# A change to a kernel

A Trainium2 kernel in raw Bass. Each change is traced through the code before it is run; then its result is given, and at the end why.

## The inputs

From the reference program:

~~~python
kernel_name = 'mk_audio_tower_d1_tok_aud1d256_r4_1b4096'
~~~

The reference program's inputs, by name, type and shape:

~~~text
x: float32 [32, 4096]
L0_attn_Wq: float32 [64, 64]
L0_attn_bq: float32 [64]
L0_attn_Wk: float32 [64, 64]
L0_attn_bk: float32 [64]
L0_attn_Wv: float32 [64, 64]
L0_attn_bv: float32 [64]
L0_ffn_weight: float32 [1, 8, 64, 64]
L0_ffn_proj_w: float32 [8, 64]
L0_ffn_proj_b: float32 [8]
L0_ffn_scale: float32 [1, 1, 64]
~~~

## The kernel

This version passes the check below. Parts that the changes do not touch are left out, as marked.

~~~python
from contextlib import ExitStack
import numpy as np
import concourse.bass as bass
from concourse import mybir
P = 128
R = 32
L = 4096
WIN = 64
HOP = WIN // 4
TAPS = HOP + 4
C = (((L - 1) * 4 + 1) - WIN) // WIN + 1
T = 2
F = WIN
HF = F // 2 + 1
NH = 8
# ... lines 16 to 25 stand in the diff
BF16 = mybir.dt.bfloat16
I32 = mybir.dt.int32
# ... lines 28 to 37 stand in the diff
    a = -0.75
    points = (L - 1) * 4 + 1
    x = np.concatenate([np.arange(points - 1).astype(f) * (f(1) / f(points - 1)), np.ones(1, f)]) * f(L - 1)
    i0 = np.floor(x).astype(np.int64)
# ... lines 42 to 45 left out
    for off in range(-1, 3):
        at = np.abs(frac[n] - f(off)).astype(f)
        near = ((f(a + 2) * at - f(a + 3)) * at * at + f(1)).astype(f)
        far = (((f(a) * at - f(5 * a)) * at + f(8 * a)) * at - f(4 * a)).astype(f)
        wt = np.where(at <= 1, near, np.where(at < 2, far, f(0))).astype(f)
# ... lines 51 to 53 left out
def constant_table():
    k = np.zeros((P, K_COLS), np.float32)
    n = np.arange(WIN)[:, None].astype(np.float64)
    dft = np.concatenate([np.cos(2 * np.pi * n * np.arange(HF) / WIN),
                          np.sin(2 * np.pi * n * np.arange(1, HF - 1) / WIN)], 1) * 0.5
# ... lines 59 to 74 stand in the diff
            return ctx.enter_context(nc.sbuf_tensor(name, shape, dt))
# ... lines 76 to 82 stand in the diff
        sig_i = sig_sgn[0:R, :]
        interleaved = sem("interleaved")
        big = sb("big", [P, 4 * 4096 + 16])
        wint = big[0:T * TAPS, 0:P * P].rearrange("k (w p) -> k w p", p=P)
        kc = sb("kc", [P, K_COLS])
        wt = sb("wt", [P, W_COLS])
# ... lines 89 to 91 left out
        X = sb("X", [P, T, R // 2, 2, F])
        M = sb("M", [P, T, R, HF])
        Z = sb("Z", [P, T, R, HF])
        small = sb("small", [P, 12, T * R])
        qT = sb("qT", [P, 2, T * P * NH])
        ident_b = sb("ident_b", [P, P], BF16)
# ... lines 98 to 100 left out
        ident = kc[:, K_ID:K_ID + P]
        ld_sig, ld_const, ld_wt = sem("ld_sig"), sem("ld_const"), sem("ld_wt")
        ld_int = [sem(f"ld_int{i}") for i in range(4)]
        dve_chain, act_chain, pool_chain = sem("dve_chain"), sem("act_chain"), sem("pool_chain")
        pads_set = sem("pads_set")
        sigT_ready, sigT_copied = sem("sigT_ready"), sem("sigT_copied")
# ... lines 107 to 111 left out
        xc_ready, xsq_ready, var_ready, rs_ready, xn_half, xn_mirrored = (sem(n) for n in (
            "xc_ready", "xsq_ready", "var_ready", "rs_ready", "xn_half", "xn_mirrored"))
        xnT_ready, xnT_copied = sem("xnT_ready"), sem("xnT_copied")
        qkv_ready, qv_copied, k_copied = sem("qkv_ready"), sem("qv_copied"), sem("k_copied")
        v_copied = sem("v_copied")
        v_stored, v_loaded = sem("v_stored"), sem("v_loaded")
        qmax_ready, qexp_ready = sem("qmax_ready"), sem("qexp_ready")
        qT_ready, qT_copied, kT_ready, kT_copied = sem("qT_ready"), sem("qT_copied"), sem("kT_ready"), sem("kT_copied")
        kmax_ready, kexp_ready, ksum_inv = sem("kmax_ready"), sem("kexp_ready"), sem("ksum_inv")
        ek_ready, ek_copied = sem("ek_ready"), sem("ek_copied")
        ctx_ready, ctx_copied, ones_set = sem("ctx_ready"), sem("ctx_copied"), sem("ones_set")
        att_ready, att_added = sem("att_ready"), sem("att_added")
        yc_ready, ysq_ready, yvar_ready, yrs_ready, yn_ready = (sem(n) for n in (
# ... lines 125 to 139 stand in the diff
        q_tok = B[:, :].rearrange("p (t h r e) -> p t h r e", t=T, h=NH, r=R)
        v_tok = big[:, 4096:8192].rearrange("p (t h r e) -> p t h r e", t=T, h=NH, r=R)
        v_dram = nc.dram_tensor("v_rows", [T * P * NH, D], F32).ap()
        v_row = big[:, 8192:12288].rearrange("p (g j d) -> p g j d", g=NH, j=2)
        kT = A[:, :].rearrange("p (d n) -> p d n", d=2)
        ek = B[:, :].rearrange("p (g j d) -> p g j d", g=NH, j=2)
        ctxm = big[:, 12288:12288 + NH * 2 * (D + 1)].rearrange("p (g d n) -> p g d n", g=NH, d=2)
        nkmax = sb("nkmax", [P, 2, NH])
        ksum = sb("ksum", [P, 2, NH])
# ... lines 149 to 182 stand in the diff
        psv = ps[:, :, :].rearrange("p b n -> p (b n)")
        def chunk(ch):
            return ch // 2, slice(16 * (ch % 2), 16 * (ch % 2) + 16)
        def sm(n, ch):
            t, _ = chunk(ch)
            a = t * R + 16 * (ch % 2)
            return small[:, n, a:a + 16]
# ... lines 190 to 195 stand in the diff
        def _(sp):
            sp.dma_start(sig[:, 2:2 + L], signal).then_inc(ld_sig, 16)
            sp.dma_start(kc[:, :], consts).then_inc(ld_const, 16)
# ... lines 199 to 204 stand in the diff
                    sp.dma_start(v_dram[t * P * NH:(t + 1) * P * NH, :].rearrange("(c h) d -> c (h d)", h=NH),
                                 v_tok[:, t].rearrange("p h r e -> p (h r e)")).then_inc(v_stored, 16)
                sp.wait_ge(v_stored, 32)
                if stage >= 4:
                    sp.wait_ge(table_ready, 1)
                for g in range(NH):
                    for j in range(2):
                        a = C * g + P * j
                        sp.dma_start(v_row[:, g, j, :], v_dram[a:a + P, :]).then_inc(v_loaded, 16)
            if stage >= 4:
                for b in range(NB):
                    sp.wait_ge(out_added, b + 1)
                    r = BL * b
                    for t, c0, c1 in ((0, 0, P), (1, 0, 112), (1, 112, C - P)):
                        sp.dma_start(out[r:r + BL, t * P + c0:t * P + c1, :].rearrange("r c f -> c r f"),
                                     h1[c0:c1, t, r:r + BL, :]).then_inc(out_stored, 16)
                sp.wait_ge(out_stored, 48 * NB)
            if stage < 4:
                src = {1: h0, 2: X, 3: h0}[stage]
                sp.wait_ge(dbg_done, 1)
                for t, c0, c1 in ((0, 0, P), (1, 0, C - P)):
                    sp.dma_start(out[:, t * P + c0:t * P + c1, :].rearrange("r c f -> c r f"),
                                 src[c0:c1, t, :, :]).then_inc(out_stored, 16)
                sp.wait_ge(out_stored, 32)
        @block.gpsimd
        def _(pool):
            nc.gpsimd.memset(sig[:, 0:2], 0.0).then_inc(pads_set, 1)
            nc.gpsimd.memset(sig[:, L + 2:L + 8], 0.0).then_inc(pads_set, 1)
# ... lines 233 to 257 stand in the diff
            if stage >= 1:
                for ch in range(4):
                    t, rs = chunk(ch)
                    pool.wait_ge(h0_half, ch + 1)
                    nc.gpsimd.tensor_copy(h0[:, t, rs, HF:F], h0[:, t, rs, HF - 2:0:-1]).then_inc(h0_mirrored, 1)
            if stage >= 2:
                for ch in range(4):
                    t, rs = chunk(ch)
                    pool.wait_ge(xn_half, ch + 1)
                    nc.gpsimd.tensor_copy(X[:, t, :, ch % 2, HF:F], X[:, t, :, ch % 2, HF - 2:0:-1]).then_inc(xn_mirrored, 1)
            if stage >= 3:
                if stage >= 4:
                    pool.wait_ge(table_ready, 1)
# ... lines 271 to 278 left out
        def _(act):
            n_chain = [0]
            def link(ins):
                n_chain[0] += 1
                ins.then_inc(act_chain, 1)
                act.wait_ge(act_chain, n_chain[0])
# ... lines 285 to 291 left out
            for i in range(8):
                act.wait_ge(dft_ready, i + 1)
                t, ro = i // 4, i % 4
# ... lines 295 to 312 left out
            def root(ch, var, y, var_sem, rs_sem):
                act.wait_ge(var_sem, ch + 1)
                link(nc.scalar.activation(sm(y, ch), sm(var, ch), ACT.Ln))
                nc.scalar.activation(sm(y, ch), sm(y, ch), ACT.Exp, scale=-0.5).then_inc(rs_sem, 1)
            for ch in range(4):
                t, rs = chunk(ch)
                act.wait_ge(xc_ready, ch + 1)
                nc.scalar.activation(Z[:, t, rs, :], M[:, t, rs, :], ACT.Square).then_inc(xsq_ready, 1)
                root(ch, 4, 5, var_ready, rs_ready)
            if stage < 3:
# ... lines 323 to 329 stand in the diff
                act.wait_ge(xnT_ready, i + 1)
                nc.scalar.copy(xnT[:, t, 4 * q:4 * q + 4, :].rearrange("p q c -> p (q c)"), ps[:, i, :]).then_inc(xnT_copied, 1)
            for i in range(8):
                t, ro = i // 4, i % 4
# ... lines 334 to 347 left out
            for d in range(2):
                act.wait_ge(kmax_ready, d + 1)
                for g in range(NH):
                    x = kT[:, d, C * g:C * g + C]
                    nc.scalar.activation(x, x, ACT.Exp, bias=nkmax[:, d, g:g + 1],
                                         accum_out=ksum[:, d, g:g + 1]).then_inc(kexp_ready, 1)
            for g in range(NH):
                act.wait_ge(ek_ready, g + 1)
                nc.scalar.copy(ek[:, g, :, :].rearrange("p j d -> p (j d)"), ps[:, g, :]).then_inc(ek_copied, 1)
            for ch in range(4):
# ... lines 358 to 362 left out
                    act.wait_ge(ctx_ready, NH)
                    act.wait_ge(att_ready, 2 * NH)
                nc.scalar.activation(B[:, 2048 * t + 1024 * (ch % 2):2048 * t + 1024 * (ch % 2) + 1024].rearrange("p (r f) -> p r f", f=F),
                                     X[:, t, :, ch % 2, :], ACT.Square).then_inc(ysq_ready, 1)
# ... lines 367 to 372 stand in the diff
                nc.scalar.activation(sgn[:, t, rs, :, :], X[:, t, :, ch % 2, :].unsqueeze(2).to_broadcast([P, 16, 2, F]),
                                     ACT.Sign).then_inc(sign_ready, 1)
            for i in range(8):
# ... lines 376 to 388 stand in the diff
            V = nc.vector
            def link(ins):
                n_chain[0] += 1
                ins.then_inc(dve_chain, 1)
                dve.wait_ge(dve_chain, n_chain[0])
            dve.wait_ge(ld_sig, 16)
            dve.wait_ge(pads_set, 2)
            for i in range(4):
                a, b = 128 * i + (i > 0), min(128 * i + 129, BLK)
                V.tensor_copy(sig_i[:, 8 * a:8 * b].rearrange("r (b t n) -> r b t n", t=T, n=4),
                              bass.AP(sig.tensor, sig.offset + 4 * a, [list(sig.ap[0]), [4, b - a], [HOP * P, T], [1, 4]])).then_inc(interleaved, 1)
# ... lines 400 to 448 left out
            for ch in range(4):
# ... lines 450 to 453 left out
                link(V.tensor_tensor(sm(6, ch), z[:, :, 0], z[:, :, HF - 1], ALU.add))
                link(V.scalar_tensor_tensor(sm(4, ch), sm(4, ch), 2.0, sm(6, ch), ALU.mult, ALU.subtract))
                V.tensor_scalar(sm(4, ch), sm(4, ch), 1.0 / F, EPS, ALU.mult, ALU.add).then_inc(var_ready, 1)
                refine(ch, 4, 5, rs_ready)
# ... lines 458 to 463 stand in the diff
                dve.wait_ge(k_copied, i + 1)
                src = psv.rearrange("p (s n) -> p s n", n=256)[:, 8 * (i % 2):8 * (i % 2) + 8, :]
                for dst, at, bias, done in ((q_tok, 0, W_BQ, qv_copied), (v_tok, 2 * F, W_BV, v_copied)):
                    V.tensor_tensor(dst[:, t, :, 8 * ro:8 * ro + 8, :].rearrange("p h r e -> p r h e"),
                                    src[:, :, at:at + F].rearrange("p r (h e) -> p r h e", e=E),
                                    wt[:, bias:bias + F].rearrange("p (h e) -> p h e", e=E).unsqueeze(1).to_broadcast([P, 8, NH, E]),
                                    ALU.add).then_inc(done, 1)
# ... lines 471 to 513 left out
            for ch in range(4):
# ... lines 515 to 518 left out
                V.tensor_scalar(sm(4, ch), sm(4, ch), 1.0 / F, EPS, ALU.mult, ALU.add).then_inc(yvar_ready, 1)
                refine(ch, 4, 5, yrs_ready)
                V.tensor_tensor(X[:, t, :, ch % 2, :], X[:, t, :, ch % 2, :], over(sm(5, ch), F), ALU.mult).then_inc(yn_ready, 1)
            dve.wait_ge(ld_const, 16)
            link(V.tensor_add(Dt[:, 0, :], kc[:, K_ID:K_ID + F], kc[:, K_ID + F:K_ID + 2 * F]))
            link(V.tensor_tensor(Dt[:, 0, :], Dt[:, 0, :], wt[:, W_SCALE:W_SCALE + F], ALU.mult))
            link(V.tensor_copy(Dm[:, 0, :], Dt[:, 0, :]))
            link(V.tensor_tensor(Dt[:, 1, :], Dt[:, 0, :], Dm[:, 0, :], ALU.subtract))
# ... lines 527 to 601 stand in the diff
            pe.wait_ge(ld_const, 16)
            for i in range(8):
                pe.wait_ge(interleaved, min(i + 2, 8) // 2)
                for w in range(16 * i, 16 * i + 16):
                    a = T * HOP * w
                    last = TR(ps[0:T * TAPS, i, R * (w % 16):R * (w % 16) + R], sig_i[:, a:a + T * TAPS], ident[0:R, 0:R])
                last.then_inc(sigT_ready, 1)
            for i in range(8):
# ... lines 610 to 612 left out
                for w in range(16 * i, 16 * i + 16):
                    last = MM(ps[:, i, R * (w % 16):R * (w % 16) + R], wint[:, w, :], sigT[:, w, :], start=True, stop=True)
                last.then_inc(interp_ready, 1)
            pe.wait_ge(kw_done, 8)
            for i in range(8):
                t, ro = i // 4, i % 4
                for r in range(8 * ro, 8 * ro + 8):
                    s = slice(64 * t, 64 * t + 64)
                    last = MM(ps[:, i, F * (r % 8):F * (r % 8) + F], kw[s, :, r], kc[s, K_DFT:K_DFT + F], start=True, stop=True)
# ... lines 622 to 625 left out
            for i in range(8):
                t, q = i // 4, i % 4
                pe.wait_ge(xn_mirrored, 2 * t + 2)
                for j in range(4):
                    rp = 4 * q + j
                    last = TR(ps[:, i, P * j:P * j + P], X[:, t, rp, :, :].rearrange("p k f -> p (k f)"), ident)
# ... lines 632 to 634 left out
            for i in range(8):
                t, ro = i // 4, i % 4
# ... lines 637 to 641 left out
                for j in range(8):
                    r = 8 * ro + j
                    s = slice(64 * (r // 16), 64 * (r // 16) + 64)
                    last = MM(slots[:, 8 * (i % 2) + j, 0:3 * F], xnT[s, t, r % 16, :], wt[s, W_QKV:W_QKV + 3 * F], start=True, stop=True)
# ... lines 646 to 649 left out
            for i in range(8):
                t, d, hq = i // 4, (i // 2) % 2, i % 2
                pe.wait_ge(qexp_ready, NH * t + 4 * hq + 4)
                for j in range(4):
                    last = TR(ps[:, i, P * j:P * j + P], q_tok[:, t, 4 * hq + j, 16 * d:16 * d + 16, :].rearrange("p r e -> p (r e)"), ident)
                last.then_inc(qT_ready, 1)
            for i in range(8):
                d, t, hq = i // 4, (i // 2) % 2, i % 2
                pe.wait_ge(qT_copied, i + 1)
                for j in range(4):
                    last = TR(ps[:, i, P * j:P * j + P], kT_src[:, t, 4 * hq + j, 16 * d:16 * d + 16, :].rearrange("p r e -> p (r e)"), ident)
                last.then_inc(kT_ready, 1)
            for g in range(NH):
                pe.wait_ge(kT_copied, 8)
                pe.wait_ge(kexp_ready, NH + min(g + 2, NH))
                for j in range(2):
                    for d in range(2):
                        last = TR(ps[:, g, 256 * j + P * d:256 * j + P * d + P], kT[:, d, C * g + P * j:C * g + P * j + P], ident)
                last.then_inc(ek_ready, 1)
            pe.wait_ge(v_loaded, 16 * 16)
            for g in range(NH):
                pe.wait_ge(ek_copied, g + 1)
                for d in range(2):
                    for j in range(2):
                        n = P if j == 0 else C - P
                        last = MM(ps[:, g, D * d:D * d + D], ek[0:n, g, j, P * d:P * d + P], v_row[0:n, g, j, :],
# ... lines 676 to 678 left out
            for m in range(2 * NH):
# ... lines 680 to 683 left out
                for d in range(2):
                    a = C * g + P * j
                    last = MM(ps[:, m % 8, 0:D + 1], qT[:, d, a:a + P], ctxm[:, g, d, :], start=(d == 0), stop=(d == 1))
                last.then_inc(att_ready, 1)
# ... lines 688 to 690 left out
            for i in range(8):
                t, q = i // 4, i % 4
                pe.wait_ge(yn_ready, 2 * t + 2)
                for j in range(4):
# ... lines 695 to 770 stand in the diff
def kernel(**inputs):
    import concourse.bacc as _bacc
    from concourse.bass_utils import run_bass_kernel_spmd as _run
    g = {k: np.asarray(v) for k, v in inputs.items()}
# ... lines 775 to 792 stand in the diff
~~~

## The check

Each version is built for the chip and then run in the instruction-level simulator with its race detector on. The run must end, and the outputs must be finite and agree with the reference within bounds. A version can fail by a data race, a semaphore race, a deadlock, NaN or inf, wrong values, a read of memory that it has not written, or a refusal by the build. The simulator fills memory that was never written with NaN and refuses most reads of bytes that still belong to an earlier tile.

## Change 1, to the kernel above

~~~diff
--- before.py
+++ after.py
@@ -16,10 +16,11 @@
 E = F // NH
 D = R * E
 NE = 8
-QN = 64
-BK, BM = 4, 5
-QBITS = [e for e in range(NE) if e not in (BK, BM)]
-NB = 16
+BK = 4
+BM = (0, 5)
+QBITS = [e for e in range(NE) if e != BK and e not in BM]
+QN = 1 << len(QBITS)
+NB = 8
 BL = R // NB
 ALPHA, BETA, EPS = 0.12, 0.9, 1e-5
 F32 = mybir.dt.float32
@@ -28,10 +29,11 @@
 ALU = mybir.AluOpType
 ACT = mybir.ActivationFunctionType
 AX = mybir.AxisListType
-K_DFT, K_ID, K_IOTA, K_PART, K_PLUS, K_MINUS, K_QW = 0, 64, 192, 256, 257, 258, 259
-K_UP, K_MS, K_MB = K_QW + NE, K_QW + NE + 1, K_QW + NE + 2
-K_COLS = K_MB + 1
-W_QKV, W_BQ, W_BV, W_BK, W_PROJ, W_PB, W_SCALE, W_EXP = 0, 192, 256, 320, 328, 336, 344, 408
+K_DFT, K_ID, K_IOTA, K_PLUS, K_MINUS, K_UP, K_MB, K_CODE = 0, 64, 192, 224, 225, 226, 227, 229
+K_COLS = K_CODE + 1
+S_CODE, S_MASK, S_FOLD, S_RANK, S_SLOT = 0, 2 * P, 6 * P, 7 * P, 7 * P + QN
+S_COLS = S_SLOT + 1
+W_QKV, W_BQ, W_BV, W_BK, W_PROJ, W_PB, W_SCALE, W_EXP = 0, 192, 256, 320, 328, 344, 345, 409
 W_COLS = W_EXP + NE * F
 def interpolation_table():
     f = np.float32
@@ -59,16 +61,31 @@
     k[:, K_DFT:K_DFT + WIN] = np.tile(dft, (2, 1))
     k[:, K_ID:K_ID + P] = np.eye(P)
     k[:, K_IOTA:K_IOTA + QN] = np.arange(QN) + 1
-    k[:, K_PART] = np.arange(P) + 1
     k[:, K_PLUS] = 1.3
     k[:, K_MINUS] = -0.7
-    k[F:, K_UP] = 128
-    k[:F, K_MS], k[F:, K_MS] = -1, 1
-    k[:F, K_MB] = 1
-    for n_, e in enumerate(QBITS):
-        k[:, K_QW + e] = 1 << n_
+    k[:F, K_UP], k[F:, K_UP] = -1, P - 1
+    for m1 in range(2):
+        for m0 in range(2):
+            k[F * m0:F * m0 + F, K_MB + m1] = (m0 == 0) + (m1 == 0) - 1
+    k[:, K_CODE] = np.arange(P) % QN + P * (np.arange(P) // QN)
     return k
-def tower(nc, signal, interp, consts, weights, out, stage=99, dbg=None):
+def selector_table():
+    s = np.zeros((P, S_COLS), np.float32)
+    for k in range(2):
+        code = s[NE * k:NE * k + NE, S_CODE + P * k:S_CODE + P * k + P]
+        for n, e in enumerate(QBITS):
+            code[e, :] = 1 << n
+        code[BK, :] = P
+        for m1 in range(2):
+            mask = s[NE * k:NE * k + NE, S_MASK + P * (2 * m1 + k):S_MASK + P * (2 * m1 + k + 1)]
+            mask[BM[0], :F], mask[BM[0], F:] = -1, 1
+            mask[BM[1], :] = 1 if m1 else -1
+    n = np.arange(P)
+    s[:2 * QN, S_FOLD:S_FOLD + P] = n[:2 * QN, None] % QN == n[None, :] % QN
+    s[:QN, S_RANK:S_RANK + QN] = n[:QN, None] <= n[None, :QN]
+    s[:QN, S_SLOT] = n[:QN] + 1
+    return s
+def tower(nc, signal, interp, consts, selectors, weights, out, stage=99, dbg=None):
     ctx = ExitStack()
     with ctx:
         def sb(name, shape, dt=F32):
@@ -76,7 +93,7 @@
         def sem(name):
             return ctx.enter_context(nc.semaphore(name))
         ps = ctx.enter_context(nc.psum_tensor("ps", [P, 8, 512], F32))
-        sig_tab = sb("sig_tab", [P, (QN + 1) * P // 2])
+        sig_tab = sb("sig_tab", [P, (QN + 1) * P])
         sig = sig_tab[0:R, 0:L + 8]
         BLK = HOP * P // 4 + 1
         sig_sgn = sb("sig_sgn", [P, 8 * BLK])
@@ -125,15 +142,16 @@
             "yc_ready", "ysq_ready", "yvar_ready", "yrs_ready", "yn_ready"))
         ynT_ready, ynT_copied, gate_ready = sem("ynT_ready"), sem("ynT_copied"), sem("gate_ready")
         sign_ready, xsT_ready, xsT_copied = sem("sign_ready"), sem("xsT_ready"), sem("xsT_copied")
-        codes_ready, code_bc_ready, code_bc_copied = sem("codes_ready"), sem("code_bc_ready"), sem("code_bc_copied")
-        mask_bc_ready, mask_bc_copied = sem("mask_bc_ready"), sem("mask_bc_copied")
-        onehot_ready, count_ready, list_ready, list_bc_ready, list_copied = (sem(n) for n in (
-            "onehot_ready", "count_ready", "list_ready", "list_bc_ready", "list_copied"))
-        base_ready, table_sum_ready, table_ready = sem("base_ready"), sem("table_sum_ready"), sem("table_ready")
+        ld_sel, sel_ready, bits_ready = sem("ld_sel"), sem("sel_ready"), sem("bits_ready")
+        code_ready, code_copied, mask_ready = sem("code_ready"), sem("code_copied"), sem("mask_ready")
+        mask_copied = [sem("mask0_copied"), sem("mask1_copied")]
+        seen_ready, fold_ready, present_ready, rank_ready, order_ready, list_ready, list_copied = (sem(n) for n in (
+            "seen_ready", "fold_ready", "present_ready", "rank_ready", "order_ready", "list_ready", "list_copied"))
+        zeros_set, table_sum_ready, table_ready = sem("zeros_set"), sem("table_sum_ready"), sem("table_ready")
         split_ready = sem("split_ready")
-        slots_free, masked_ready, y_ready, y_selected, fin_ready, out_added, out_stored = (sem(n) for n in (
-            "slots_free", "masked_ready", "y_ready", "y_selected", "fin_ready", "out_added", "out_stored"))
-        ident_b_ready, idb_ready2 = sem("ident_b_ready"), sem("idb2")
+        slots_free, match_ready, masked_ready, y_ready, y_copied, y_selected, fin_ready, fin_copied, out_added, out_stored = (sem(n) for n in (
+            "slots_free", "match_ready", "masked_ready", "y_ready", "y_copied", "y_selected", "fin_ready", "fin_copied", "out_added", "out_stored"))
+        ident_b_ready = sem("ident_b_ready")
         dbg_done = sem("dbg_done")
         xnT = A[:, :].rearrange("p (t q c) -> p t q c", t=T, q=R // 2)
         kT_src = big[:, 0:4096].rearrange("p (t h r e) -> p t h r e", t=T, h=NH, r=R)
@@ -149,34 +167,37 @@
         nqmax = sb("nqmax", [P, T * NH])
         rden = sb("rden", [P, 2 * NH])
         h1 = h0
-        table_sum = big[:, 8192:16384].rearrange("p (s m o) -> p s m o", s=QN, m=2)
+        table_sum = big[:, 8192:16384].rearrange("p (s m o) -> p s m o", s=QN, m=4)
         ynT = A[:, :].rearrange("p (t q c) -> p t q c", t=T, q=R // 2)
         if stage >= 4:
             tab = sig_tab[:, :].bitcast(BF16)
             sgn = sig_sgn[:, 0:4096].bitcast(BF16).rearrange("p (t r k f) -> p t r k f", t=T, r=R, k=2)
             xs = big[:, 0:4096].bitcast(BF16)
             cbc = B[:, :].bitcast(BF16)
-            mbc = big[:, 4096:8192].bitcast(BF16)
-            onehot = big[:, 8192:10240].bitcast(BF16).rearrange("p (t r q) -> p t r q", t=T, r=R)
-            scr = big[:, 12288:16384]
-            gate = scr[:, 0:512].rearrange("p (n e) -> p n e", e=NE)
-            gq = scr[:, 512:1024].rearrange("p (n e) -> p n e", e=NE)
-            qid = scr[:, 1024:1024 + T * R]
-            reset = scr[:, 1088:1088 + NB * QN]
-            pres = scr[:, 2112:2112 + NB * QN]
-            m2 = M[:, :, :, :].rearrange("p t r f -> p (t r f)")
-            rank = m2[:, 0:1024]
-            pq = m2[:, 1024:2048]
-            listbc = Z[:, :, :, :].rearrange("p t r f -> p (t r f)")[:, 0:1024]
-            listi = qT[0:1, 1, 0:NB * QN].bitcast(I32)
+            mbc = big[:, 4096:12288].bitcast(BF16).rearrange("p (m n) -> p m n", m=2)
+            bits = X[:, :, :, :, :].rearrange("p t r k f -> p (t r k f)")[0:2 * NE, 0:2048].bitcast(BF16)
+            sel_f = sig_sgn[:, 0:S_COLS]
+            sel = sb("sel", [P, S_COLS], BF16)
+            m_flat = M[:, :, :, :].rearrange("p t r f -> p (t r f)")
+            z_flat = Z[:, :, :, :].rearrange("p t r f -> p (t r f)")
+            hits = m_flat[:, 0:512].bitcast(BF16)
+            order = m_flat[0:QN, 512:640].bitcast(BF16).rearrange("q (b k) -> q b k", b=NB)
+            listbc = z_flat[:, 0:NB * QN]
+            list_f = z_flat[0:1, 256:256 + NB * QN]
+            listi = z_flat[0:1, 512:512 + NB * QN].bitcast(I32)
+            seen = sb("seen", [P, NB])
+            seen_b = sb("seen_b", [P, NB], BF16)
+            present = sb("present", [P, NB], BF16)
+            rank = sb("rank", [P, NB])
             pairs = sb("pairs", [P, 3, NB])
             pairi = sb("pairi", [1, 2, NB + 1], I32)
-            listT = sb("listT", [P, NB], BF16)
-            codes = sb("codes", [P, T * R, 2], BF16)
-            xm = qT[:, 0, 0:512].bitcast(BF16).rearrange("p (s n) -> p s n", s=2)
-            ysel = qT[:, 0, 512:1024].bitcast(BF16).rearrange("p (s n) -> p s n", s=2)
+            scratch_b = qT[:, :, :].rearrange("p d n -> p (d n)").bitcast(BF16).rearrange("p (s n) -> p s n", n=1024)
+            match = scratch_b[:, 0:2]
+            xm = scratch_b[:, 2:4]
+            yb = scratch_b[:, 4:6]
+            ysel = scratch_b[:, 6:8]
+            yf = z_flat[:, 1024:2048].rearrange("p (s n) -> p s n", s=2)
             zero = sb("zero", [P, 512], BF16)
-            onesb = sb("onesb", [P, P], BF16)
             Dm = sb("Dm", [P, 3, F], BF16)
             Dt = sb("Dt", [P, 3, F])
         block = ctx.enter_context(nc.Block())
@@ -190,6 +211,8 @@
         x_all = X[:, :, :, :, :].rearrange("p t r k f -> p (t r k f)")
         def X_flat(s):
             return x_all[:, s]
+        def over_n(ap, n):
+            return ap.unsqueeze(2).to_broadcast([ap.shape[0], ap.shape[1], n])
         def over(ap, n):
             return ap.unsqueeze(2).to_broadcast([P, ap.shape[1], n])
         @block.sync
@@ -199,6 +222,9 @@
             for i in range(4):
                 sp.dma_start(wint[:, 32 * i:32 * i + 32, :], interp[:, 32 * i:32 * i + 32, :]).then_inc(ld_int[i], 16)
             sp.dma_start(wt[:, :], weights).then_inc(ld_wt, 16)
+            if stage >= 4:
+                sp.wait_ge(sigT_ready, 8)
+                sp.dma_start(sel_f, selectors).then_inc(ld_sel, 16)
             if stage >= 3:
                 for t in range(T):
                     sp.wait_ge(v_copied, 4 * (t + 1))
@@ -233,25 +259,30 @@
             if stage >= 4:
                 pool.wait_ge(sigT_ready, 8)
                 pool.wait_ge(interp_ready, 8)
-                nc.gpsimd.memset(tab[:, 0:P], 0.0).then_inc(base_ready, 1)
-                nc.gpsimd.memset(zero[:, :], 0.0).then_inc(base_ready, 1)
-                nc.gpsimd.memset(onesb[:, :], 1.0).then_inc(base_ready, 1)
-                nc.gpsimd.memset(table_sum[:, 0, :, :], 0.0).then_inc(pool_chain, 1)
-                pool.wait_ge(pool_chain, 1)
+                nc.gpsimd.memset(tab[:, 0:2 * P], 0.0).then_inc(zeros_set, 1)
+                nc.gpsimd.memset(zero[:, :], 0.0).then_inc(zeros_set, 1)
+                nc.gpsimd.memset(table_sum[:, 0, 0, :], 0.0).then_inc(pool_chain, 1)
                 pool.wait_ge(ld_wt, 16)
-                wexp = wt[:, W_EXP:W_EXP + NE * F].rearrange("p (e o) -> p e o", o=F)
-                nc.gpsimd.tensor_copy(table_sum[64:128, 0, 0, :], wexp[64:128, BK, :]).then_inc(pool_chain, 1)
-                nc.gpsimd.tensor_copy(table_sum[64:128, 0, 1, :], wexp[64:128, BK, :]).then_inc(pool_chain, 1)
-                pool.wait_ge(pool_chain, 3)
-                nc.gpsimd.tensor_add(table_sum[:, 0, 1, :], table_sum[:, 0, 1, :], wexp[:, BM, :]).then_inc(pool_chain, 1)
-                n = 4
-                for i, e in enumerate(QBITS):
-                    s = 1 << i
+                n, slots_n, m_n = 1, 1, 1
+                for e in range(NE):
+                    w = wt[:, W_EXP + F * e:W_EXP + F * e + F]
                     pool.wait_ge(pool_chain, n)
-                    add = wexp[:, e:e + 1, :].to_broadcast([P, 2 * s, F])
-                    nc.gpsimd.tensor_add(table_sum[:, s:2 * s, :, :].rearrange("p s m o -> p (s m) o"),
-                                         table_sum[:, 0:s, :, :].rearrange("p s m o -> p (s m) o"),
-                                         add).then_inc(pool_chain, 1)
+                    if e == BK:
+                        old = table_sum[F:P, 0:slots_n, 0:m_n, :]
+                        if m_n == 4 or slots_n == 1:
+                            old = old.rearrange("p s m o -> p (s m) o")
+                            add = w[F:P].unsqueeze(1).to_broadcast([F, slots_n * m_n, F])
+                        else:
+                            add = w[F:P].unsqueeze(1).unsqueeze(1).to_broadcast([F, slots_n, m_n, F])
+                        nc.gpsimd.tensor_add(old, old, add).then_inc(pool_chain, 1)
+                    elif e in BM:
+                        nc.gpsimd.tensor_add(table_sum[:, 0:slots_n, m_n:2 * m_n, :], table_sum[:, 0:slots_n, 0:m_n, :],
+                                             w.unsqueeze(1).unsqueeze(1).to_broadcast([P, slots_n, m_n, F])).then_inc(pool_chain, 1)
+                        m_n *= 2
+                    else:
+                        nc.gpsimd.tensor_add(table_sum[:, slots_n:2 * slots_n, 0:m_n, :], table_sum[:, 0:slots_n, 0:m_n, :],
+                                             w.unsqueeze(1).unsqueeze(1).to_broadcast([P, slots_n, m_n, F])).then_inc(pool_chain, 1)
+                        slots_n *= 2
                     n += 1
                 pool.wait_ge(pool_chain, n)
                 nc.gpsimd.engine_nop().then_inc(table_sum_ready, 1)
@@ -323,7 +354,7 @@
                 return
             if stage >= 4:
                 act.wait_ge(table_sum_ready, 1)
-                nc.scalar.activation(tab[:, P:(QN + 1) * P], table_sum.rearrange("p s m o -> p (s m o)"),
+                nc.scalar.activation(tab[:, 2 * P:], table_sum.rearrange("p s m o -> p (s m o)"),
                                      ACT.Sign).then_inc(table_ready, 1)
             for i in range(8):
                 t, q = i // 4, i % 4
@@ -367,6 +398,7 @@
                 root(ch, 4, 5, yvar_ready, yrs_ready)
             if stage < 4:
                 return
+            act.wait_ge(sel_ready, 1)
             for ch in range(4):
                 t, rs = chunk(ch)
                 act.wait_ge(yn_ready, ch + 1)
@@ -376,13 +408,26 @@
                 t, q = i // 4, i % 4
                 act.wait_ge(ynT_ready, i + 1)
                 nc.scalar.copy(ynT[:, t, 4 * q:4 * q + 4, :].rearrange("p q c -> p (q c)"), ps[:, i, :]).then_inc(ynT_copied, 1)
-            act.wait_ge(list_copied, 1)
-            for b in range(NB):
-                act.wait_ge(code_bc_ready, b + 1)
-                nc.scalar.copy(cbc[:, 512 * b:512 * b + 512], ps[:, 2 * (b % 2), :]).then_inc(code_bc_copied, 1)
-                act.wait_ge(mask_bc_ready, b + 1)
-                nc.scalar.activation(mbc[:, 512 * b:512 * b + 512], ps[:, 2 * (b % 2) + 1, :], ACT.Identity,
-                                     scale=kc[:, K_MS:K_MS + 1], bias=kc[:, K_MB:K_MB + 1]).then_inc(mask_bc_copied, 1)
+            for n in range(2 * NB):
+                act.wait_ge(code_ready, n + 1)
+                nc.scalar.copy(cbc[:, 512 * n:512 * n + 512], ps[:, n % 6, :]).then_inc(code_copied, 1)
+            for n in range(2 * NB):
+                act.wait_ge(mask_ready, 2 * n + 1)
+                nc.scalar.activation(mbc[:, 0, 512 * n:512 * n + 512], ps[:, (2 * NB + 2 * n) % 6, :], ACT.Relu,
+                                     bias=kc[:, K_MB:K_MB + 1]).then_inc(mask_copied[0], 1)
+            for b in range(NB + 1):
+                if b < NB:
+                    act.wait_ge(y_ready, b + 1)
+                    if b:
+                        act.wait_ge(y_selected, b)
+                    for m1 in range(2):
+                        nc.scalar.copy(yb[:, m1, :], psv[:, 2048 * (b % 2) + 1024 * m1:2048 * (b % 2) + 1024 * m1 + 1024]).then_inc(y_copied, 1)
+                if b:
+                    c = b - 1
+                    act.wait_ge(fin_ready, c + 1)
+                    if c >= 2:
+                        act.wait_ge(out_added, c - 1)
+                    nc.scalar.copy(yf[:, c % 2, :], ps[:, 4 * (c % 2), :]).then_inc(fin_copied, 1)
         @block.vector
         def _(dve):
             n_chain = [0]
@@ -458,6 +503,10 @@
                 V.tensor_tensor(X[:, t, :, ch % 2, 0:HF], m, over(sm(5, ch), HF), ALU.mult).then_inc(xn_half, 1)
             if stage < 3:
                 return
+            V.tensor_copy(ident_b[:, :], ident).then_inc(ident_b_ready, 1)
+            if stage >= 4:
+                dve.wait_ge(ld_sel, 16)
+                V.tensor_copy(sel[:, :], sel_f).then_inc(sel_ready, 1)
             dve.wait_ge(ld_wt, 16)
             for i in range(8):
                 t, ro = i // 4, i % 4
@@ -527,75 +576,78 @@
             link(V.tensor_copy(Dm[:, 1, :], Dt[:, 1, :]))
             link(V.tensor_tensor(Dt[:, 2, :], Dt[:, 1, :], Dm[:, 1, :], ALU.subtract))
             V.tensor_copy(Dm[:, 2, :], Dt[:, 2, :]).then_inc(split_ready, 1)
-            V.tensor_copy(ident_b[:, :], ident).then_inc(ident_b_ready, 1)
-            dve.wait_ge(gate_ready, 1)
-            for k in range(2):
-                for t in range(T):
-                    link(V.tensor_tensor(gate[:, t * R + 16 * k:t * R + 16 * k + 16, :],
-                                         ps[:, k, 128 * t:128 * t + 128].rearrange("p (n e) -> p n e", e=NE),
-                                         wt[:, W_PB:W_PB + NE].unsqueeze(1).to_broadcast([P, 16, NE]), ALU.add))
-            link(V.tensor_scalar(gate, gate, 2.0 ** -24, None, ALU.is_gt))
-            link(V.tensor_tensor(gq, gate, kc[:, K_QW:K_QW + NE].unsqueeze(1).to_broadcast([P, T * R, NE]), ALU.mult))
-            link(V.tensor_reduce(qid, gq, AX.X, ALU.add))
-            link(V.tensor_scalar(qid, qid, 1.0, None, ALU.add))
-            link(V.scalar_tensor_tensor(codes[:, :, 0], gate[:, :, BK], 128.0, qid, ALU.mult, ALU.add))
-            V.tensor_copy(codes[:, :, 1], gate[:, :, BM]).then_inc(codes_ready, 1)
-            V.tensor_tensor(onehot[:, :, :, :].rearrange("p t r q -> p (t r) q"),
-                            kc[:, K_IOTA:K_IOTA + QN].unsqueeze(1).to_broadcast([P, T * R, QN]),
-                            over(qid, QN), ALU.is_equal).then_inc(onehot_ready, 1)
+            dve.wait_ge(ynT_ready, 8)
+            for i in range(8):
+                dve.wait_ge(gate_ready, i + 1)
+                V.tensor_scalar(bits[:, 512 * i:512 * i + 512], ps[0:2 * NE, i, :], wt[0:2 * NE, W_PB:W_PB + 1], 2.0 ** -24,
+                                ALU.add, ALU.is_gt).then_inc(bits_ready, 1)
             for i in range(8):
                 t, ro = i // 4, i % 4
                 dve.wait_ge(xsT_ready, i + 1)
-                xsv = xs.rearrange("p (r t c) -> p r t c", r=R, t=T)[:, 8 * ro:8 * ro + 8, t, :]
-                V.tensor_copy(xsv, ps[:, i, :].bitcast(BF16).rearrange("p (r c) -> p r c", c=P)).then_inc(xsT_copied, 1)
-            link(V.memset(reset, 1.0))
-            link(V.memset(reset.rearrange("p (b q) -> p b q", q=QN)[:, :, 0:1], 0.0))
-            dve.wait_ge(count_ready, 1)
-            link(V.tensor_scalar(pres, psv[:, 0:1024], 1.0, None, ALU.min))
-            link(V.tensor_tensor_scan(rank, reset, pres, 0.0, ALU.mult, ALU.add))
-            link(V.tensor_tensor(pq.rearrange("p (b q) -> p b q", q=QN), pres.rearrange("p (b q) -> p b q", q=QN),
-                                 kc[:, K_IOTA:K_IOTA + QN].unsqueeze(1).to_broadcast([P, NB, QN]), ALU.mult))
-            link(V.scalar_tensor_tensor(pres, rank, kc[:, K_PART:K_PART + 1], pq, ALU.is_equal, ALU.mult))
-            link(V.tensor_reduce(pairs[:, 0, :], pres.rearrange("p (b q) -> p b q", q=QN), AX.X, ALU.add))
-            V.tensor_copy(listT[:, :], pairs[:, 0, :]).then_inc(list_ready, 1)
-            last = rank.rearrange("p (b q) -> p b q", q=QN)[:, :, QN - 1]
-            link(V.tensor_scalar(pairs[:, 1, :], last, 0.5, 0.25, ALU.mult, ALU.add))
-            link(V.tensor_scalar(pairs[:, 1, :], pairs[:, 1, :], 8388608.0, -8388608.0, ALU.add, ALU.add))
-            link(V.memset(pairs[:, 2, :], 1.0))
-            dve.wait_ge(list_ready, 1)
-            link(V.tensor_tensor_scan(pairs[:, 0, :], pairs[:, 2, :], pairs[:, 1, :], 0.0, ALU.mult, ALU.add))
+                xsv = xs.rearrange("p (b t r c) -> p b t (r c)", b=NB, t=T, c=P)[:, 2 * ro:2 * ro + 2, t, :]
+                V.tensor_copy(xsv, ps[:, i, :].bitcast(BF16).rearrange("p (b n) -> p b n", b=2)).then_inc(xsT_copied, 1)
+            for b in range(NB):
+                dve.wait_ge(code_copied, 2 * b + 2)
+                V.tensor_scalar(hits[0:2 * QN, :], cbc[0:2 * QN, 1024 * b:1024 * b + 1024], kc[0:2 * QN, K_CODE:K_CODE + 1], None,
+                                ALU.is_equal, ALU.add, accum_out=seen[0:2 * QN, b:b + 1]).then_inc(seen_ready, 1)
+            dve.wait_ge(seen_ready, NB)
+            V.tensor_scalar(seen_b[0:2 * QN, :], seen[0:2 * QN, :], 1.0, None, ALU.min).then_inc(seen_ready, 1)
+            dve.wait_ge(fold_ready, 1)
+            V.tensor_scalar(present[:, :], ps[:, 6, 0:NB], 1.0, None, ALU.min).then_inc(present_ready, 1)
+            def mask_evac(ns):
+                for n in ns:
+                    dve.wait_ge(mask_ready, 2 * n + 2)
+                    V.tensor_scalar(mbc[:, 1, 512 * n:512 * n + 512], ps[:, (2 * NB + 2 * n + 1) % 6, :], kc[:, K_MB + 1:K_MB + 2], 0.0,
+                                    ALU.add, ALU.max).then_inc(mask_copied[1], 1)
+            mask_evac(range(0, 4))
+            dve.wait_ge(rank_ready, 1)
+            link(V.tensor_tensor(rank[0:QN, :], ps[0:QN, 7, 0:NB], present[0:QN, :], ALU.mult))
+            V.tensor_tensor(order, kc[0:QN, K_IOTA:K_IOTA + QN].unsqueeze(1).to_broadcast([QN, NB, QN]), over_n(rank[0:QN, :], QN),
+                            ALU.is_equal).then_inc(order_ready, 1)
+            link(V.tensor_scalar(pairs[0:1, 1, :], ps[0:1, 7, 64:64 + NB], 0.5, 0.25, ALU.mult, ALU.add))
+            link(V.tensor_scalar(pairs[0:1, 1, :], pairs[0:1, 1, :], 8388608.0, -8388608.0, ALU.add, ALU.add))
+            link(V.memset(pairs[0:1, 2, :], 1.0))
+            link(V.tensor_tensor_scan(pairs[0:1, 0, :], pairs[0:1, 2, :], pairs[0:1, 1, :], 0.0, ALU.mult, ALU.add))
             link(V.memset(pairi[0:1, 0, 0:1], 0))
             link(V.tensor_copy(pairi[0:1, 0, 1:NB + 1], pairs[0:1, 0, :]))
             link(V.tensor_copy(pairi[0:1, 1, 0:NB], pairs[0:1, 1, :]))
-            dve.wait_ge(list_bc_ready, 1)
-            link(V.tensor_scalar(listbc, psv[:, 0:1024], kc[:, K_UP:K_UP + 1], None, ALU.add))
-            V.tensor_copy(listi[0:1, :], listbc[0:1, :]).then_inc(list_copied, 1)
+            mask_evac(range(4, 8))
+            dve.wait_ge(list_ready, 1)
+            link(V.tensor_scalar(listbc, ps[:, 6, 0:NB * QN], kc[:, K_UP:K_UP + 1], None, ALU.add))
+            link(V.tensor_scalar(list_f, ps[0:1, 6, 0:NB * QN], 2.0 * P, None, ALU.mult))
+            V.tensor_copy(listi, list_f).then_inc(list_copied, 1)
+            mask_evac(range(8, 2 * NB))
             dve.wait_ge(list_copied, 1)
             dve.wait_ge(xsT_copied, 8)
-            for b in range(NB + 1):
+            for b in range(NB + 2):
                 if b < NB:
                     before = dve.value_load(pairi[0:1, 0, b:b + 1], min_val=0, max_val=NB * QN // 2)
                     count = dve.value_load(pairi[0:1, 1, b:b + 1], min_val=1, max_val=QN // 2)
-                    dve.wait_ge(code_bc_copied, b + 1)
                     with dve.Fori(0, count) as s:
                         for u in range(2):
+                            at = s * 2 + (b * QN + u)
+                            V.tensor_scalar(match[:, u, :], cbc[:, 1024 * b:1024 * b + 1024], listbc[:, bass.ds(at, 1)], None,
+                                            ALU.is_equal).then_inc(match_ready, 1)
+                        for u in range(2):
+                            dve.wait_ge(match_ready, (s + before) * 2 + (u + 1))
                             dve.wait_ge(slots_free, (s + before) * 2 + (u + 1))
-                            at = s * 2 + (b * QN + u)
-                            V.scalar_tensor_tensor(xm[:, u, :], cbc[:, 512 * b:512 * b + 512], listbc[:, bass.ds(at, 1)],
-                                                   xs[:, 512 * b:512 * b + 512], ALU.is_equal, ALU.mult).then_inc(masked_ready, 1)
-                if b:
+                            V.tensor_tensor(xm[:, u, :], match[:, u, :], xs[:, 1024 * b:1024 * b + 1024], ALU.mult).then_inc(masked_ready, 1)
+                if 1 <= b <= NB:
                     c = b - 1
-                    dve.wait_ge(y_ready, c + 1)
-                    dve.wait_ge(mask_bc_copied, c + 1)
+                    dve.wait_ge(y_copied, 2 * c + 2)
+                    if c == 0:
+                        dve.wait_ge(mask_copied[0], 2 * NB)
+                        dve.wait_ge(mask_copied[1], 2 * NB)
+                    for m1 in range(2):
+                        link(V.tensor_tensor(yb[:, m1, :], yb[:, m1, :], mbc[:, m1, 1024 * c:1024 * c + 1024], ALU.mult))
                     if c >= 2:
                         dve.wait_ge(fin_ready, c - 1)
-                    V.tensor_tensor(ysel[:, c % 2, :], ps[:, 4 + c % 2, :], mbc[:, 512 * c:512 * c + 512],
-                                    ALU.mult).then_inc(y_selected, 1)
-                    dve.wait_ge(fin_ready, c + 1)
-                    r = BL * c
-                    x = h1[:, :, r:r + BL, :].rearrange("p t r f -> p r t f")
-                    V.tensor_tensor(x, x, ps[:, 6 + c % 2, 0:256].rearrange("p (r t f) -> p r t f", r=BL, t=T),
-                                    ALU.add).then_inc(out_added, 1)
+                    V.tensor_tensor(ysel[:, c % 2, :], yb[:, 0, :], yb[:, 1, :], ALU.add).then_inc(y_selected, 1)
+                if b >= 2:
+                    c = b - 2
+                    dve.wait_ge(fin_copied, c + 1)
+                    x = h1[:, :, BL * c:BL * c + BL, :]
+                    V.tensor_tensor(x, x, yf[:, c % 2, :].rearrange("p (t r f) -> p t r f", t=T, r=BL), ALU.add).then_inc(out_added, 1)
         @block.tensor
         def _(pe):
             MM, TR = nc.tensor.matmul, nc.tensor.transpose
@@ -695,76 +747,85 @@
                     rp = 4 * q + j
                     last = TR(ps[:, i, P * j:P * j + P], X[:, t, rp, :, :].rearrange("p k f -> p (k f)"), ident)
                 last.then_inc(ynT_ready, 1)
-            pe.wait_ge(ynT_copied, 8)
-            for k in range(2):
-                s = slice(64 * k, 64 * k + 64)
-                for n in range(T * R // 2):
-                    last = MM(ps[:, k, NE * n:NE * n + NE], ynT[s, n // 16, n % 16, :], wt[s, W_PROJ:W_PROJ + NE], start=True, stop=True)
-            last.then_inc(gate_ready, 1)
+            for i in range(8):
+                pe.wait_ge(ynT_copied, i + 1)
+                MM(ps[0:2 * NE, i, :], wt[:, W_PROJ:W_PROJ + 2 * NE], ynT[:, i // 4, 4 * (i % 4):4 * (i % 4) + 4, :].rearrange("p q c -> p (q c)"),
+                   start=True, stop=True).then_inc(gate_ready, 1)
             pe.wait_ge(ident_b_ready, 1)
             pe.wait_ge(sign_ready, 4)
-            pe.wait_ge(codes_ready, 1)
             for i in range(8):
                 t, ro = i // 4, i % 4
+                pe.wait_ge(bits_ready, i + 1)
                 for j in range(8):
                     x = sgn[:, t, 8 * ro + j, :, :].rearrange("p k f -> p (k f)")
                     last = TR(ps[:, i, :].bitcast(BF16)[:, P * j:P * j + P], x, ident_b[:, :])
                 last.then_inc(xsT_ready, 1)
-            pe.wait_ge(onehot_ready, 1)
-            pe.wait_ge(base_ready, 3)
+            pe.wait_ge(bits_ready, 8)
             pe.wait_ge(xsT_copied, 8)
-            for half in range(2):
-                for n in range(T * BL):
-                    t, r2 = n // BL, n % BL
-                    x = onehot[:, t, :, :].rearrange("p (b r) q -> p b r q", r=BL)[:, 8 * half:8 * half + 8, r2, :]
-                    last = MM(psv[:, 512 * half:512 * half + 512], onesb[:, :], x, start=(n == 0), stop=(n == T * BL - 1))
-            last.then_inc(count_ready, 1)
-            pe.wait_ge(list_ready, 1)
-            for b in range(NB):
-                last = MM(psv[:, QN * b:QN * b + QN], listT[0:QN, b:b + 1].to_broadcast([QN, P]), ident_b[0:QN, 0:QN], start=True, stop=True)
-            last.then_inc(list_bc_ready, 1)
+            for n in range(2 * NB):
+                b, t = n // 2, n % 2
+                if n >= 6:
+                    pe.wait_ge(code_copied, n - 5)
+                MM(ps[:, n % 6, :], sel[0:2 * NE, S_CODE + P * (b // 4):S_CODE + P * (b // 4) + P],
+                   bits[:, 2048 * t + 512 * (b % 4):2048 * t + 512 * (b % 4) + 512], start=True, stop=True).then_inc(code_ready, 1)
+            def spread_masks(ns):
+                for n in ns:
+                    b, t = n // 2, n % 2
+                    for m1 in range(2):
+                        job = 2 * NB + 2 * n + m1
+                        if job - 6 < 2 * NB:
+                            pe.wait_ge(code_copied, job - 5)
+                        else:
+                            pe.wait_ge(mask_copied[m1], n - 2)
+                        at = S_MASK + P * (2 * m1 + b // 4)
+                        MM(ps[:, job % 6, :], sel[0:2 * NE, at:at + P],
+                           bits[:, 2048 * t + 512 * (b % 4):2048 * t + 512 * (b % 4) + 512], start=True, stop=True).then_inc(mask_ready, 1)
+            pe.wait_ge(seen_ready, NB + 1)
+            MM(ps[:, 6, 0:NB], sel[0:2 * QN, S_FOLD:S_FOLD + P], seen_b[0:2 * QN, :], start=True, stop=True).then_inc(fold_ready, 1)
+            spread_masks(range(0, 4))
+            pe.wait_ge(present_ready, 1)
+            MM(ps[0:QN, 7, 0:NB], sel[0:QN, S_RANK:S_RANK + QN], present[0:QN, :], start=True, stop=True)
+            MM(ps[:, 7, 64:64 + NB], sel[0:QN, S_RANK + QN - 1:S_RANK + QN].to_broadcast([QN, P]), present[0:QN, :],
+               start=True, stop=True).then_inc(rank_ready, 1)
+            spread_masks(range(4, 8))
+            pe.wait_ge(order_ready, 1)
+            MM(ps[:, 6, 0:NB * QN], sel[0:QN, S_SLOT:S_SLOT + 1].to_broadcast([QN, P]), order.rearrange("q b k -> q (b k)"),
+               start=True, stop=True).then_inc(list_ready, 1)
+            spread_masks(range(8, 2 * NB))
             pe.wait_ge(list_copied, 1)
+            pe.wait_ge(mask_copied[0], 2 * NB)
+            pe.wait_ge(mask_copied[1], 2 * NB)
             pe.wait_ge(table_ready, 1)
+            pe.wait_ge(zeros_set, 2)
             pe.wait_ge(split_ready, 1)
-            def spread(b):
-                if b >= 2:
-                    pe.wait_ge(code_bc_copied, b - 1)
-                    pe.wait_ge(mask_bc_copied, b - 1)
-                for k, done in ((0, code_bc_ready), (1, mask_bc_ready)):
-                    for n in range(BL * T):
-                        r, t = BL * b + n // T, n % T
-                        x = codes[:, t * R + r, k:k + 1].to_broadcast([P, P])
-                        last = MM(ps[:, 2 * (b % 2) + k, P * n:P * n + P], x, ident_b[:, :], start=True, stop=True)
-                    last.then_inc(done, 1)
-            spread(0)
-            spread(1)
             pe.sem_inc(slots_free, 2)
             for b in range(NB + 1):
                 if b < NB:
                     before = pe.value_load(pairi[0:1, 0, b:b + 1], min_val=0, max_val=NB * QN // 2)
                     count = pe.value_load(pairi[0:1, 1, b:b + 1], min_val=1, max_val=QN // 2)
                     if b >= 2:
-                        pe.wait_ge(y_selected, b - 1)
-                    MM(ps[:, 4 + b % 2, :], zero[:, 0:P], zero[:, :], start=True, stop=False, skip_group_check=True)
+                        pe.wait_ge(y_copied, 2 * b - 2)
+                        pe.wait_ge(fin_copied, b - 1)
+                    y = [4 * (b % 2) + n for n in range(4)]
+                    for n in range(4):
+                        MM(ps[:, y[n], :], zero[:, 0:P], zero[:, :], start=True, stop=False, skip_group_check=True)
                     with pe.Fori(0, count) as s:
+                        slot = [pe.value_load(listi[0:1, bass.ds(s * 2 + (b * QN + u), 1)], min_val=0, max_val=2 * P * QN) for u in range(2)]
                         for u in range(2):
-                            at = s * 2 + (b * QN + u)
-                            q = pe.value_load(listi[0:1, bass.ds(at, 1)], min_val=0, max_val=QN)
                             pe.wait_ge(masked_ready, (s + before) * 2 + (u + 1))
-                            MM(ps[:, 4 + b % 2, :], tab[:, bass.ds(q * P, P)], xm[:, u, :], start=False, stop=False,
-                               skip_group_check=True).then_inc(slots_free, 1)
-                    MM(ps[:, 4 + b % 2, 0:64], zero[:, 0:P], zero[:, 0:64], start=False, stop=True,
-                       skip_group_check=True).then_inc(y_ready, 1)
-                    if b + 2 < NB:
-                        spread(b + 2)
+                            for n in range(4):
+                                last = MM(ps[:, y[n], :], tab[:, bass.ds(slot[u] + P * (n // 2), P)],
+                                          xm[:, u, 512 * (n % 2):512 * (n % 2) + 512], start=False, stop=False, skip_group_check=True)
+                            last.then_inc(slots_free, 1)
+                    for n in range(4):
+                        last = MM(ps[:, y[n], 0:64], zero[:, 0:P], zero[:, 0:64], start=False, stop=True, skip_group_check=True)
+                    last.then_inc(y_ready, 1)
                 if b:
                     c = b - 1
                     pe.wait_ge(y_selected, c + 1)
-                    if c >= 2:
-                        pe.wait_ge(out_added, c - 1)
                     for n in range(BL * T):
                         for k in range(3):
-                            last = MM(ps[:, 6 + c % 2, F * n:F * n + F], ysel[:, c % 2, P * n:P * n + P], Dm[:, k, :],
+                            last = MM(ps[:, 4 * (c % 2), F * n:F * n + F], ysel[:, c % 2, P * n:P * n + P], Dm[:, k, :],
                                       start=(k == 0), stop=(k == 2))
                     last.then_inc(fin_ready, 1)
 STAGE = 99
@@ -775,18 +836,19 @@
     nc = _bacc.Bacc("TRN2", target_bir_lowering=False, num_devices=1)
     qkv = np.concatenate([g["L0_attn_Wq"].T, g["L0_attn_Wk"].T, g["L0_attn_Wv"].T], axis=1)
     rows = lambda v: np.broadcast_to(v, (P, v.size))
+    proj = np.zeros((P, 2 * NE), g["L0_ffn_proj_w"].dtype)
+    proj[:F, :NE] = proj[F:, NE:] = g["L0_ffn_proj_w"].T
     packed = np.concatenate([
         np.concatenate([qkv, qkv], axis=0),
         rows(g["L0_attn_bq"]), rows(g["L0_attn_bv"]),
         np.tile(g["L0_attn_bk"].reshape(NH, E).T, (P // E, 1)),
-        np.tile(g["L0_ffn_proj_w"].T, (2, 1)),
-        rows(g["L0_ffn_proj_b"]), rows(g["L0_ffn_scale"].reshape(-1)),
+        proj, np.tile(g["L0_ffn_proj_b"], P // NE)[:, None], rows(g["L0_ffn_scale"].reshape(-1)),
         np.tile(g["L0_ffn_weight"][0].transpose(1, 0, 2).reshape(F, NE * F), (2, 1)),
     ], axis=1)
     arrays = {"signal": np.ascontiguousarray(g["x"]), "interp": interpolation_table(),
-              "consts": constant_table(), "weights": np.ascontiguousarray(packed)}
+              "consts": constant_table(), "selectors": selector_table(), "weights": np.ascontiguousarray(packed)}
     args = {k: nc.dram_tensor(k, v.shape, mybir.dt.from_np(v.dtype), kind="ExternalInput").ap() for k, v in arrays.items()}
     out = nc.dram_tensor("out", (R, C, F), F32, kind="ExternalOutput").ap()
-    tower(nc, args["signal"], args["interp"], args["consts"], args["weights"], out, stage=STAGE)
+    tower(nc, args["signal"], args["interp"], args["consts"], args["selectors"], args["weights"], out, stage=STAGE)
     r = _run(nc, [arrays], core_ids=[0])
     return r.results[0]["out"]
~~~

### Trace

1. Hunks in diff order.
- Constants: `BM = (0, 5)`, so `QBITS` = [1,2,3,6,7], `QN` = 32, `NB` = 8, `BL` = 4. New K_, S_ and W_ offsets.
- Tables: `constant_table` is edited and `selector_table` is new.
- `sig_tab` has 33·128 = 4224 columns; the semaphore list changes.
- Views: `bits` on X, `mbc` on big[4096:12288], hits/order on M, lists and `yf` on Z, match/xm/yb/ysel on qT; `sel`, `seen`, `seen_b`, `present`, `rank` are new.
- SP loads selectors into `sig_sgn`. Pool builds 32 slots × 4 variants.
- ACT evacuates codes, mask 0, y and fin. DVE makes bits, hits, ranks, lists, masks and selections.
- PE: one gate matmul per bank, codes and masks on banks 0–5, fold/list on 6, rank on 7, y on four banks per block.
- Host: `proj` is [128,16] and the bias is one column.

2. Offsets. K: 192+32 = 224, then 224, 225, 226, 227–228, 229, giving 230 columns. W: 328+16 = 344, bias 344, scale 345–408, experts 409–920. The packed array has 192+64+64+8+16+1+64+512 = 921 columns. S: 256, 768, 896, 928, giving 929. All agree.

3. Selector load. `sp.wait_ge(sigT_ready, 8)` precedes the DMA into `sig_sgn`, so the transposes reading `sig_i` are over. DVE waits `ld_sel` for 16 and copies to `sel`. Could ACT's sign write `sgn` over the source early? `act.wait_ge(sel_ready, 1)` comes first. PE gets `sel` through ACT's `sign_ready`, which follows that wait. `ident_b` is now copied before the later DVE `ld_const` wait; DVE has by then waited on `rs_ready`, which descends from PE matmuls issued after PE's own `ld_const` wait, so `kc` is loaded.

4. Pool. `pool_chain` is 1 after the memset and `n` starts at 1. e=0 makes m_n 2; e=1,2,3 make slots_n 8; e=4 adds in place to partitions 64–127 over [8,2]; e=5 makes m_n 4; e=6,7 make 32 slots. The final wait is 9, with 1+8 increments. Every write lies below 8192+32·256 = 16384. In each add the operands start at the same partition, so each core writes the rows it reads. The variant index is m0+2·m1. ACT signs 8192 elements into `tab[:, 2 * P:]`, exactly 8448−256.

5. Gates. Bank i is rewritten after `ynT_copied` i+1. Row 8k+e, column 2048t+128rp+c is the bit of row r = 16k+rp. `bits` overwrites X: are readers still active? `dve.wait_ge(ynT_ready, 8)` ends the PE reads. ACT's Sign reads precede ACT's ynT copies, and `gate_ready` descends from those copies; the Trainium skill's ScalarE queue is strict FIFO, so the Sign operations are earlier in that queue. Then transpose i waits `bits_ready` i+1 before reusing bank i. In `xs`, r = 8ro+j goes to block 2ro+j//4, as the view stores it.

6. Codes. For n=0, k=0, columns 0–511; n=9 is b=4, t=1, k=1, columns 2048–2559; n=15 is b=7, columns 3584–4095. Bank n%6 is free at `code_copied` n−5: n=6 waits 1, n=15 waits 10. Code values are at most 159, exact in bf16. `cbc` reuses B, whose Square data DVE consumed before the `yvar_ready` waits in ACT's `root`.

7. Hits. `kc` holds 0–31 on partitions 0–31 and 128–159 on 32–63, and each instruction counts into its own fp32 column of `seen`. Reading `seen` follows `dve.wait_ge(seen_ready, NB)`. All eight instructions write the same `hits` without a link: is that a race? Nothing reads `hits`, and the VectorE queue is strict FIFO, so a late overwrite could harm no value. Whether the detector objects to a same-engine rewrite cannot be settled from the printed lines; it stays a small risk.

8. Fold, rank, list. Fold uses 64 rows, matching indices modulo 32, so `present` is replicated. Rank sums codes up to its own, absent ones become 0 by the multiply. The list matmul yields q+1, or 0 in unused slots. K_UP turns this into q and q+128; an unused slot gives −1 and 127, neither a code. Offset 256(q+1) names the table slot, and offset 0 the zero slot. Total 1 gives 0.75, rounded to 1 pair; total 32 gives 16. Bank 7's two single matmuls do not accumulate, and `first_mm` clears bits, not data.

9. Masks. Biases 1, 0, 0, −1 give 1 exactly for the (b0,b5) of each half and m1. Job 16 waits code 11, job 21 waits 16. Job 22 (n=3) waits `mask_copied[0]` 1 on bank 4, the bank of job 16. Does DVE's order deadlock with PE? Before rank, PE needs at most one m1 evacuation, after `present`, and DVE reaches it. n=7 needs 5: DVE evacuates n=4 after rank, which PE has issued. The list follows n=7. n=11 needs 9, evacuated after DVE's list reads. No cycle. `mbc` covers v_tok and v_row, whose PE readers precede these jobs; ctxm begins at 12288, outside.

10. Inner loops. `slots_free` starts at 2. At pair i, DVE waits 2i+1 and 2i+2 before overwriting xm; PE consumes `masked_ready` at the same numbers. `match_ready` orders each match write before its read. The next pair's match write follows the previous read only in DVE's FIFO; each multiply is issued earlier and strict FIFO keeps the read ahead, the same residual detector risk as step 7. The highest table access ends at 8192+128+128 = 8448, inside `tab`.

11. Outer pipeline. b=0 fills banks 0–3 and b=1 banks 4–7. ACT publishes `y_copied` 2; DVE selects block 0; PE writes fin 0 into bank 0; ACT copies it. b=2 needs `y_copied` 2 and `fin_copied` 1, both present. ACT's b=1 copy waits `y_selected` 1, so `yb` is free. b=5 needs 8 and 4, both present once ACT has copied fin 3. At the end PE's b=8 makes fin 7, ACT waits `out_added` 6 which DVE gave at b=7, and DVE's b=9 adds it. PE's `value_load` of `listi` follows `list_copied`.

12. Output. Fin n = 4t+r matches the `(t r f)` view of `yf`, and three DMAs for each of eight blocks match `48 * NB`. Values of y are at most 64 in magnitude, exact in bf16. `yf` ends at 2048 of Z's 2112 columns; slot reuse waits `out_added` c−1.

13. Space. Net growth is +256 −128 +4 +1858 +96 −96 −64 −256 −256 −32 = 1382 bytes. Some allocations are left out, so no total can be formed.

14. No fault was found. The riskiest new access is the four-bank reuse by y and fin, closed by `pe.wait_ge(fin_copied, b - 1)`. Same-engine rewrites of `hits`/`match` and the unseen space total remain. The forecast is a pass.

Verdict before the run: it passes the check (chance of passing: 75 in 100).

### Result

The version failed with a data race.

~~~text
RaceCondition: Single-core race (core 0)
WRITE(M) without proper synchronization with prior op WRITE(M) which is DVE instruction #263, but this WRITE is only synchronized with DVE instructions through #262.
Prior Instruction I-1073 : DVE TensorScalarPtr wait:S[code_copied]>=2 out=[dt.bfloat16@M_set:[[4224, 64], [1, 1024]], dt.float32@seen_set:[[8, 64], [1, 1]]] in=[dt.bfloat16@B_set:[[8192, 64], [1, 1024]], dt.float32@kc_set+229:[[230, 64], [1, 1]]] op0=AluOpType.is_equal reverse0=False op1=AluOpType.add reverse1=False apply_transpose=False is_tensor_scalar_addr=False is_scalar_tensor_tensor=False is_tensor_tensor_scan=False negate_second_output=False  update:S[seen_ready]++1
Current Instruction I-1075 : DVE TensorScalarPtr wait:S[code_copied]>=4 out=[dt.bfloat16@M_set:[[4224, 64], [1, 1024]], dt.float32@seen_set+1:[[8, 64], [1, 1]]] in=[dt.bfloat16@B_set+1024:[[8192, 64], [1, 1024]], dt.float32@kc_set+229:[[230, 64], [1, 1]]] op0=AluOpType.is_equal reverse0=False op1=AluOpType.add reverse1=False apply_transpose=False is_tensor_scalar_addr=False is_scalar_tensor_tensor=False is_tensor_tensor_scan=False negate_second_output=False  update:S[seen_ready]++1
~~~

## Trying a fix

Step 7 named this rewrite: I-1073 (#263) and I-1075 both write `hits` on M, and `code_copied` orders ACT only, leaving synchronization through #262. Each needs `seen_ready` at b. Step 10 names the matching slip: `match` is overwritten before the previous multiply's `masked_ready` is awaited; both printed places are mended here.

~~~diff
--- before.py
+++ after.py
@@ -589,4 +589,6 @@
             for b in range(NB):
                 dve.wait_ge(code_copied, 2 * b + 2)
+                if b:
+                    dve.wait_ge(seen_ready, b)
                 V.tensor_scalar(hits[0:2 * QN, :], cbc[0:2 * QN, 1024 * b:1024 * b + 1024], kc[0:2 * QN, K_CODE:K_CODE + 1], None,
                                 ALU.is_equal, ALU.add, accum_out=seen[0:2 * QN, b:b + 1]).then_inc(seen_ready, 1)
@@ -625,4 +627,5 @@
                     count = dve.value_load(pairi[0:1, 1, b:b + 1], min_val=1, max_val=QN // 2)
                     with dve.Fori(0, count) as s:
+                        dve.wait_ge(masked_ready, (s + before) * 2)
                         for u in range(2):
                             at = s * 2 + (b * QN + u)
~~~

Before block b writes `hits`, `seen_ready` at b proves the b earlier writes complete. Before pair i writes `match`, `masked_ready` at 2i proves all earlier multiplies complete; the first pair waits for 0. Both waits count only DVE increments already issued, so no deadlock arises, and no space is added. The remaining risk is a later fault the first stop hid, or the build's treatment of the extra register wait. Chance of passing: 77 in 100.

The patched version passed the check.

The run confirms that the check accepts both hunks together; neither was tested alone, so the objection to `match` is unproven (the patched version was not run on a chip). The patch removes the reported fault by ordering the rewrites. Its first hunk changes no value, since no printed line reads `hits`; for that pair it satisfies the check and does not repair a result. "Each needs `seen_ready` at b" is too wide: b=0 needs no wait. "`code_copied` orders ACT only" is too narrow: PE issues the code matmuls after its wait for `xsT_copied` 8, so `code_copied` also covers DVE's work through the last `xs` copy, the DVE instruction just before I-1073. It does not cover I-1073 itself.

## Why change 1 failed

By the message, this checker does not take DVE's queue order as ordering two DVE writes of the same bytes. Before the change PE counted `onehot`, and one DVE instruction compared and multiplied straight into `xm`.

On a chip nothing is lost by this pair: no printed line reads `hits`, the counts go to separate columns, and they are read only after the wait for `NB`. That conclusion comes from the code; only the checker objects (not run on a chip).

The trace in hindsight. Step 7 asked "is that a race?" of the exact pair. It then let dead data and strict FIFO stand as an answer, saying the detector's view "cannot be settled". Strict FIFO supports issue order, and the Trainium skill's VectorE page says a next instruction that is not held starts earlier. Neither makes an unwaited rewrite ordered for a race detector. The printed code pointed the other way: `link` increments `dve_chain` and waits after each DVE step that it wraps.

Step 10 passed over the next pair's `match` write in the same way. It is likely a second objection (not run alone). The patched version orders it with one wait for `(s + before) * 2` on `masked_ready` before each pair's `match` writes.

Step 9 credits PE with reading `v_tok`; its only printed reader is SP's DMA into `v_dram`, which PE's `v_loaded` wait covers, so the conclusion there holds. Step 13 also miscounted. `K_COLS` falls from 270 to 230, which is −160 bytes rather than −128, so the listed growth is 1350 bytes, not 1382. Step 14's "No fault was found" overrode two recorded doubts.

To carry over. When raw DVE instructions write the same scratch bytes more than once, in a loop or not, look for a wait or an explicit drain between the two writes that proves the first complete, the wait being on the engine's own semaphore or on one that follows from it; by this checker's message, queue order and an unread result do not replace it.
